# A change to a kernel

A Trainium2 kernel in raw Bass. Each change is traced through the code before it is run; then its result is given, and at the end why.

## The inputs

From the reference program:

~~~python
kernel_name = 'mk_hybrid_d1_jaxref_r8_807b40'
~~~

The reference program's inputs, by name, type and shape:

~~~text
L0_attn_a_x: float32 [2, 2048, 128]
L0_attn_a_w_qkv: float32 [128, 3072]
L0_attn_a_w_conv: float32 [16, 1, 13, 1]
L0_attn_a_w_fc: float32 [1024, 128]
L0_attn_a_b_fc: float32 [128]
L0_attn_b_W_attn: float32 [128, 384]
L0_attn_b_b_attn: float32 [384]
L0_attn_b_W_proj: float32 [128, 128]
L0_attn_b_b_proj: float32 [128]
L0_ffn_w_gate: float32 [352, 128]
L0_ffn_w_up: float32 [352, 128]
L0_ffn_w_down: float32 [128, 352]
~~~

## The kernel

This version passes the check below. Parts that the changes do not touch are left out, as marked.

~~~python
from contextlib import ExitStack
import concourse.bass as bass
from concourse import mybir
F32 = mybir.dt.float32
BF16 = mybir.dt.bfloat16
ALU = mybir.AluOpType
ACT = mybir.ActivationFunctionType
AX = mybir.AxisListType.X
P = 128
B, N = 2, 2048
NT = N // P
TILES = B * NT
# ... lines 13 to 17 left out
WO = 114
WI = WO + 2 * HALO
NW = 3
GRP = NW * WO
NG = -(-N // GRP)
NPAD = NG * GRP + 2 * HALO
HG = 4
U = HG * B
CH = H * DH // P
ITERS = 6
WN = NW * NG
LEAD = 2 * ITERS
F = 352
NWT = 6 * P + F
FK = (P, P, F - 2 * P)
BLK = 16
PN = TILES // 2
QN = TILES // 4
FILL = 4
HB, D = 16, 8
QD = 4
QW = QD * P
RG = 4
HR = HB // RG
VW = D + HR * D
RND = 4194304.0
RND_MIN = RND * (1.0 + 2.0 ** -7)
GATE_BANK, X_BANK, T_BANK, OUT_BANK = 0, 7, 5, 5
# ... lines 46 to 52 stand in the diff
          wg_d, wu_d, wd_d, eye_d, scaled_eye_d, tri_d, blockmask_d, headones_d, rowhead_d, valid_d, centre_d, out_d):
    with ExitStack() as ctx:
        def sb(name, shape, dt=F32):
            return ctx.enter_context(nc.sbuf_tensor(name, shape, dt))
        class Signals(dict):
            def __missing__(self, name):
                self[name] = ctx.enter_context(nc.semaphore(name))
                return self[name]
        s = Signals()
        def need(eng, name, value):
            if not (isinstance(value, int) and value <= 0):
                eng.wait_ge(s[name], value)
        X = sb("X", [P, TILES, P])
        eye_store = sb("eye", [P, P + 2])
        eye = eye_store[:, 0:P]
        stats = sb("stats", [P, TILES, 6])
        mv = sb("mv", [P, TILES, 2])
        ln = sb("ln", [P, 4, TILES])
        lnc = sb("lnc", [P, 5])
        one = lnc[:, 4:5]
        rstd, shift = ln[:, 1, :], ln[:, 3, :]
        arena = sb("arena", [P, HG * B * NG * GRP])
        used = [0]
        def part(n):
            used[0] += n
            return arena[:, used[0] - n:used[0]]
        AT = arena[:, :].rearrange("p (g n) -> p g n", g=HG)
        a_bd, aT_bd, wqkvT = (arena[:, k:k + n].rearrange("p (u c) -> p u c", c=P) for k, n in
# ... lines 81 to 147 left out
        xb = part(QW).rearrange("p (k c) -> p k c", c=P)
        xbT, eq, ek, qk = (part(QW) for _ in range(4))
# ... lines 150 to 155 left out
        state, ynT = ([part(P) for _ in range(2)] for _ in range(2))
        qbd = [t[:, :].rearrange("p (h t) -> p h t", t=QW) for t in (wqkv, qbd1)]
        vbd = [t[:, 0:QD * HB * VW].rearrange("p (k n) -> p k n", k=QD) for t in (early0, early1)]
        ps = ctx.enter_context(nc.psum_tensor("ps", [P, 8, 512], F32))
        psf = ps[:, :, :].rearrange("p a b -> p (a b)")
        def banks(k, n, width):
            return psf[:, k * 512:(k + n) * 512].rearrange("p (u n) -> p u n", n=width)
        def quad_banks(q):
            return banks(2 * (q % 2), 2, 2 * P)
        def pair_bank(g):
            return 4 + g % 4
        def unit(n):
            b, g = divmod(n, HG)
            return b, g, B * g + b
        def of_batch(t, b):
            return t.rearrange("p (g b) c -> p g b c", b=B)[:, :, b, :]
        def score_bank(w):
            return 2 if w < LEAD else 7
        def conv_bank(w):
            return 3 if w < LEAD - 2 else 4 + w % 2
        def ffn_tiles(p, n):
            return p * TILES + n
        def ffn_pairs(p, n):
            return p * PN + n
        def ffn_quads(p, n):
            return p * QN + n
        def x_bank(q):
# ... lines 183 to 188 stand in the diff
        @block.sync
        def _(sp):
            xv = x_d.rearrange("b (t p) c -> p (b t) c", p=P)
            def load_x(q):
                sp.dma_start(X[:, q * QD:(q + 1) * QD, :], xv[:, q * QD:(q + 1) * QD, :]).then_inc(s[f"x_loaded{q}"], 16)
            def load_qk(half):
                for k in range(2):
                    c = k * CH + half * CH // 2
                    sp.dma_start(wqkvT[:, c:c + CH // 2, :],
                                 wqkvT_d[c * P:(c + CH // 2) * P, :].rearrange("(c p) n -> p c n", p=P)).then_inc(s[f"qk_loaded{half}"], 16)
            load_x(0)
            sp.dma_start(eye_store[:, :], eye_d).then_inc(s["eye_loaded"], 16)
            load_x(1)
            load_x(2)
            load_qk(0)
            load_x(3)
            load_x(4)
            load_qk(1)
            for q in range(5, QN):
                load_x(q)
            sp.wait_ge(s["wn_zeroed"], 1)
            for j, w in enumerate((wg_d, wu_d)):
                sp.dma_start(wn[:, 3 * j * P:(3 * j + 2) * P].rearrange("p (c n) -> p c n", n=P),
                             w[0:2 * P, :].rearrange("(c p) n -> p c n", p=P)).then_inc(s["ffn_loaded"], 16)
                sp.dma_start(wn[0:FK[2], (3 * j + 2) * P:(3 * j + 3) * P], w[2 * P:F, :]).then_inc(s["ffn_loaded"], 16)
            sp.dma_start(wn[:, 6 * P:NWT], wd_d).then_inc(s["ffn_loaded"], 16)
            sp.dma_start(band[:, :, :], band_d).then_inc(s["band_loaded"], 16)
# ... lines 216 to 236 left out
        def _(g):
# ... lines 238 to 240 left out
            def ffn(p):
# ... lines 242 to 259 left out
                def step(r):
# ... lines 261 to 263 left out
                    if 0 <= r - 1 < PN:
# ... lines 265 to 324 left out
            def lin_cap(q, t, ready, done):
                g.wait_ge(s[ready], q + 1)
                nc.gpsimd.tensor_scalar(out=t, in0=t, scalar1=1.0, scalar2=0.0, op0=ALU.min, op1=ALU.max).then_inc(s[done], 1)
            def lin_qk(q):
                g.wait_ge(s["lin_kcum_done"], q + 1)
                need(g, "lin_den_done", q)
                tt(out=qk, in0=phq[q % 2], in1=kcum[q % 2], op=ALU.mult).then_inc(s["lin_qk_done"], 1)
            def lin_select(n):
                g.wait_ge(s["lin_raw_copied"], n + 1)
                need(g, "lin_num_done", n - 1)
                nc.gpsimd.affine_select(out=masked[n % 2][:, 8:16, :], in_=raw.rearrange("p (h t) -> p h t", t=P),
                                        pattern=[[0, 8], [1, P]], compare_op=ALU.is_ge, fill=0.0, base=0,
                                        channel_multiplier=-1).then_inc(s["lin_masked_pool"], 1)
            for n in range(TILES):
                if n % QD == 0 and n > 0:
                    layernorm_moments(1, n // QD - 1)
                if n in ATT_FILL:
                    step0(ATT_FILL[n])
            layernorm_moments(1, QN - 1)
            g.wait_ge(s["b_loaded"], 16 * 8)
            for r in range(PN + 3):
                step0(r)
                if r == 16:
                    lin_qk(0)
                finish0(r)
                if r == 15:
                    lin_cap(0, eq, "lin_eq_done", "lin_eq_capped")
# ... lines 352 to 358 stand in the diff
                q, phase = (n + 1) // QD + 1, (n + 1) % QD
# ... lines 360 to 371 stand in the diff
                if n in LIN_FILL:
                    step1(LIN_FILL[n])
            layernorm_moments(3, QN - 1)
            for r in range(PN + 3):
                step1(r)
        @block.scalar
        def _(a):
            act = nc.scalar.activation
            def held(name, value):
                a.wait_ge(s[name], value)
                a.nop(nofuse=True)
            def normalise_tiles(q):
                a.wait_ge(s["moment_step"], (q + 1) * QD)
                for t in range(q * QD, q * QD + 3):
                    last = act(XN[:, t, :], X[:, t, :], ACT.Identity, scale=rstd[:, t:t + 1], bias=shift[:, t:t + 1])
                last.then_inc(s["xn_act"], 1)
            def xnT_copy(q):
                b, t = divmod(q * QD, NT)
                a.wait_ge(s["xnT_done"], q + 1)
                act(xl[:, b, t // 2 * 4:t // 2 * 4 + 2 * QD].rearrange("p (t k) -> p t k", k=2), quad_banks(q)[:, :, P:P + 2],
                    ACT.Copy).then_inc(s["xl_copied"], 1)
                act(XNT[:, b, HALO + t * P:HALO + (t + QD) * P].rearrange("p (k c) -> p k c", c=P), quad_banks(q)[:, :, 0:P],
                    ACT.Copy).then_inc(s["xnT_copied"], 1)
            def product_copy(t, g):
                a.wait_ge(s["pairs_done"], g + 1)
                act(t[:, g % 4 * 4:g % 4 * 4 + 4, :], banks(pair_bank(g), 1, P), ACT.Copy).then_inc(s["pairs_copied_act"], 1)
            def g_copy(t, k, bank):
                a.wait_ge(s["g_done"], k + 1)
                act(t[:, :, k % 2 * HM // 2:(k % 2 + 1) * HM // 2].rearrange("p b (h m) -> p b h m", m=M),
                    ps[:, bank, :].rearrange("p (h b m) -> p b h m", b=B, m=M), ACT.Copy,
# ... lines 402 to 418 left out
            act(aT_bd[:, 0:4, :], banks(0, 1, P), ACT.Copy).then_inc(s["aT_copied"], 1)
            a.wait_ge(s["aT_summed"], 1)
            act(aT_bd[:, 4:8, :], banks(1, 1, P), ACT.Copy).then_inc(s["aT_copied"], 1)
            def weights_copy():
                a.wait_ge(s["wT_done"], 1)
                act(wguT[:, :].rearrange("p (g n) -> p g n", g=2), ps[:, 5:7, 0:F], ACT.Copy)
                act(wdT[:, 0:2, :], ps[:, 7, 0:2 * P].rearrange("p (c n) -> p c n", n=P), ACT.Copy)
                act(wdT[0:FK[2], 2, :], ps[0:FK[2], 7, 2 * P:3 * P], ACT.Copy).then_inc(s["wT_copied"], 1)
            weights_copy()
            def mh_copy(k):
                a.wait_ge(s["mh_done"], k + 1)
                act(Mh[:, CH * k:CH * (k + 1), :], banks(3 * k + 3, 2, P), ACT.Copy).then_inc(s["mh_copied"], 1)
            def newton_y(i, hf):
# ... lines 432 to 434 left out
                act(y[:, 4 * hf:4 * hf + 4, :], banks(hf, 1, P), ACT.Copy, scale=0.25 if i else small[:, 2:3]).then_inc(s["y_copied"], 1)
# ... lines 436 to 438 left out
            def att1_copy(w):
                a.wait_ge(s["conv_done"], w + 1)
                act(AT[:, :, w * WO:(w + 1) * WO], ps[:, conv_bank(w), 0:HG * WO].rearrange("p (g n) -> p g n", g=HG),
                    ACT.Copy).then_inc(s["conv_copied"], 1)
# ... lines 443 to 462 left out
            def att3_copies(n):
                for k in (1, 3):
                    a.wait_ge(s["p3T_done"], 4 * n + k + 1)
                    act(P3T[:, 4 * k:4 * k + 4, :], banks(5, 1, P), ACT.Copy).then_inc(s["p3T_copied_act"], 1)
            def att3_value(n):
                a.wait_ge(s["av_done"], n + 1)
                a.wait_ge(s["s3_recip"], n + 1)
                act(y3[:, unit(n)[2], :], ps[:, 6, 0:P], ACT.Copy, scale=m3[:, 2, n % B:n % B + 1]).then_inc(s["y3_done"], 1)
            def w3_copy(b, k):
                a.wait_ge(s["w3_done"], 3 * b + k + 1)
                act(of_batch((y3T, Fv, W3)[k], b), banks(W3_BANKS[b][k], 1, P), ACT.Copy).then_inc(s["w3_copied"], 1)
# ... lines 474 to 498 left out
            def ffn(p):
# ... lines 500 to 508 left out
                def xT_copy(q):
                    n = ffn_quads(p, q)
                    a.wait_ge(s["fx_T"], n + 1)
                    need(a, "f_up", ffn_tiles(p, (q - 1) * QD))
                    act(xT[q % 2], ps[:, x_bank(q), :].rearrange("p (k c) -> p k c", k=QD), ACT.Copy).then_inc(s["fx_T_copied"], 1)
# ... lines 514 to 518 left out
                def hT_copy(r):
                    n = ffn_pairs(p, r)
                    need(a, "f_down", n - 1)
                    for k in range(2):
                        a.wait_ge(s["fh_T"], 2 * n + k + 1)
                        act(hT[r % 2][:, k, :, :], ps[:, T_BANK + k, 0:3 * P].rearrange("p (c n) -> p c n", c=3),
                            ACT.Copy).then_inc(s["fh_T_copied"], 1)
                def down_copy(r):
                    n = ffn_pairs(p, r)
                    a.wait_ge(s["f_down"], n + 1)
                    act(X[:, 2 * r:2 * r + 2, :], ps[:, T_BANK + 1, 0:2 * P].rearrange("p (k c) -> p k c", k=2), ACT.Copy).then_inc(s["f_x_done"], 1)
                def offset_x(q):
                    n = ffn_quads(p, q)
                    a.wait_ge(s["fx_ratio"], n + 1)
                    need(a, "fx_grid", n)
                    act(xoff[:, :], ps[:, X_BANK, :], ACT.Square, scale=SQ).then_inc(s["fx_offset"], 1)
                    a.wait_ge(s["fx_offset"], 2 * n + 1)
                    act(xoff[:, :], xoff[:, :], ACT.Identity, bias=lnc[:, 3:4]).then_inc(s["fx_offset"], 1)
                def offset_h(r):
                    n = ffn_pairs(p, r)
                    a.wait_ge(s["fh_ratio"], n + 1)
                    need(a, "fh_grid", n - 1)
                    act(hoff[r % 2][:, :].rearrange("p (k n) -> p k n", k=2), up_banks(r), ACT.Square, scale=SQ).then_inc(s["fh_offset"], 1)
                    a.wait_ge(s["fh_offset"], 2 * n + 1)
                    act(hoff[r % 2][:, :], hoff[r % 2][:, :], ACT.Identity, bias=lnc[:, 3:4]).then_inc(s["fh_offset"], 1)
                def step(r):
                    q = (r + FILL) // 2
                    if 0 <= r + 1 < PN:
                        silu(2 * r + 2)
                    if 0 <= r - 2 < PN:
                        hT_copy(r - 2)
                    if 0 <= r + 1 < PN:
                        silu(2 * r + 3)
                    if r % 2 == 0 and 0 < q <= QN:
                        xT_copy(q - 1)
                    if r % 2 == 0 and q < QN:
                        offset_x(q)
                    if r % 2 and q + 1 < QN:
# ... lines 557 to 562 stand in the diff
            (step0, normalise0), (step1, normalise1) = ffn(0), ffn(1)
            def lin_norm(q):
                a.wait_ge(s["moment_step"], 2 * TILES + (q + 1) * QD)
                need(a, "lin_xT_done", q)
                for k in range(QD):
                    t = q * QD + k
                    last = act(xb[:, k, :], X[:, t, :], ACT.Identity, scale=rstd[:, t:t + 1], bias=shift[:, t:t + 1])
                last.then_inc(s["lin_xb_done"], 1)
# ... lines 571 to 581 stand in the diff
            def lin_pk(q):
                a.wait_ge(s["lin_pkT_done"], q + 1)
                need(a, "lin_state_added", lin_states((q - 1) * QD))
                act(pk[q % 2], ps[:, FRONT_A, :].rearrange("p (k c) -> p k c", c=P), ACT.Copy).then_inc(s["lin_pk_copied"], 1)
            def lin_spread(q):
                a.wait_ge(s["lin_rden_done"], q + 1)
                need(a, "lin_rdenT_done", q)
                act(rdenB.rearrange("p (k h i) -> p k h i", k=QD, i=D), rden.unsqueeze(3).broadcast_to([P, QD, HB, D]),
                    ACT.Copy).then_inc(s["lin_rden_spread"], 1)
            def lin_raw(n):
                a.wait_ge(s["lin_s23_done"], n + 1)
                need(a, "lin_masked_pool", n)
                act(raw.rearrange("p (a n) -> p a n", a=2), ps[:, SCORE_BANK + 2:SCORE_BANK + 4, :], ACT.Copy).then_inc(s["lin_raw_copied"], 1)
            def lin_yT(n):
                a.wait_ge(s["lin_num_done"], n + 1)
                need(a, "lin_proj_done", n - 1)
                act(ynT[n % 2], ps[:, NUM_BANK, 0:P], ACT.Copy).then_inc(s["lin_yT_copied"], 1)
            normalise0(0)
            for r in ATT_FILL.values():
                step0(r)
            a.wait_ge(s["b_loaded"], 16 * 8)
            for r in range(PN + 3):
                step0(r)
                if r == 11:
                    lin_norm(0)
# ... lines 607 to 637 stand in the diff
                    step1(LIN_FILL[n])
            for r in range(PN + 3):
                step1(r)
        @block.vector
        def _(v):
            tt, ts, stt = nc.vector.tensor_tensor, nc.vector.tensor_scalar, nc.vector.scalar_tensor_tensor
            reduce, copy, recip = nc.vector.tensor_reduce, nc.vector.tensor_copy, nc.vector.reciprocal
            def tile_stats(p, t):
                nc.vector.bn_stats(out=stats[:, t, :], in_=X[:, t, :]).then_inc(s["stats_raw"], 1)
                v.wait_ge(s["stats_raw"], p * TILES + t + 1)
                nc.vector.bn_aggr(out=mv[:, t, :], in_=stats[:, t, :]).then_inc(s["stats_done"], 1)
            def normalise_tile(q):
                v.wait_ge(s["moment_step"], (q + 1) * QD)
                t = q * QD + 3
                ts(out=XN[:, t, :], in0=X[:, t, :], scalar1=rstd[:, t:t + 1], scalar2=shift[:, t:t + 1],
                   op0=ALU.mult, op1=ALU.add).then_inc(s["xn_dve"], 1)
            def product_copy(t, g):
                v.wait_ge(s["pairs_done"], g + 1)
                copy(out=t[:, g % 4 * 4:g % 4 * 4 + 4, :], in_=banks(pair_bank(g), 1, P)).then_inc(s["pairs_copied_dve"], 1)
            for q in range(QN):
                v.wait_ge(s[f"x_loaded{q}"], 16)
                for t in range(q * QD, (q + 1) * QD):
                    tile_stats(0, t)
                if q > 0:
                    normalise_tile(q - 1)
            product_copy(kqM, 0)
            product_copy(kqM, 1)
            normalise_tile(QN - 1)
# ... lines 666 to 796 left out
            def ffn(p):
# ... lines 798 to 834 left out
                    v.wait_ge(s["f_up"], ffn_tiles(p, 2 * r + 2))
# ... lines 836 to 852 left out
                def step(r):
                    q = (r + FILL) // 2
                    x_new, x_old = r % 2 == 0 and q < QN, r % 2 == 1 and q < QN
                    if 0 <= r < PN:
# ... lines 857 to 861 left out
                    if 0 <= r < PN:
# ... lines 863 to 865 left out
                    if 0 <= r - 1 < PN:
                        move_h(r - 1)
                    if 0 <= r < PN:
# ... lines 869 to 871 left out
                    if 0 <= r < PN:
# ... lines 873 to 875 left out
                    if p == 0 and 0 <= r - 3 < PN:
# ... lines 877 to 879 left out
                    if 0 <= r < PN:
# ... lines 881 to 883 left out
            def lin_phi(q):
                v.wait_ge(s["lin_eq_capped"], q + 1)
                need(v, "lin_qk_done", q - 1)
                stt(out=phq[q % 2], in0=ps[:, FRONT_B, :], scalar=bias_qk[:, 2:3], in1=eq, op0=ALU.add,
                    op1=ALU.max).then_inc(s["lin_phq_done"], 1)
                v.wait_ge(s["lin_ek_capped"], q + 1)
                need(v, "lin_s23_done", (q - 1) * QD)
                stt(out=phk[q % 2], in0=ps[:, FRONT_A, :], scalar=bias_qk[:, 3:4], in1=ek, op0=ALU.add,
                    op1=ALU.max).then_inc(s["lin_phk_done"], 1)
            def lin_scan(q):
                v.wait_ge(s["lin_phk_done"], q + 1)
                need(v, "lin_qk_done", q - 1)
                fresh = q % (NT // QD) == 0
                if not fresh:
                    v.wait_ge(s["lin_kcum_done"], q)
                nc.vector.tensor_tensor_scan(out=kcum[q % 2], data0=one[:, 0:1].broadcast_to([P, QW]), data1=phk[q % 2],
                                             initial=0.0 if fresh else kcum[1 - q % 2][:, QW - 1:QW], op0=ALU.mult,
                                             op1=ALU.add).then_inc(s["lin_kcum_done"], 1)
            def lin_v(q):
                v.wait_ge(s["lin_v_done"], q + 1)
                need(v, "lin_num_done", (q - 1) * QD)
                need(v, "lin_state_added", lin_states((q - 1) * QD))
                tt(out=vbd[q % 2].rearrange("p k (h w) -> p k h w", w=VW)[:, :, :, 0:D],
                   in0=ps[:, FRONT_B, :].rearrange("p (k h j) -> p k h j", k=QD, j=D),
                   in1=bias_v[:, :].rearrange("p (h j) -> p h j", j=D).unsqueeze(1).broadcast_to([P, QD, HB, D]),
                   op=ALU.add).then_inc(s["lin_v_copied"], 1)
            def lin_den(q):
                v.wait_ge(s["lin_den_done"], q + 1)
                ts(out=den, in0=ps[:, FRONT_B, 0:QD * HB].rearrange("p (k h) -> p k h", h=HB), scalar1=1e-6, scalar2=None,
                   op0=ALU.add).then_inc(s["lin_den_copied"], 1)
# ... lines 914 to 923 stand in the diff
                last.then_inc(s["lin_qbd_done"], 1)
            def lin_mask(n):
                v.wait_ge(s["lin_s01_done"], n + 1)
                need(v, "lin_num_done", n - 1)
                tt(out=masked[n % 2][:, 0:8, :], in0=psf[:, SCORE_BANK * QW:(SCORE_BANK + 2) * QW].rearrange("p (h t) -> p h t", t=P),
                   in1=tri[:, :].unsqueeze(1).broadcast_to([P, 8, P]), op=ALU.mult).then_inc(s["lin_masked_dve"], 1)
            def lin_state(n):
                v.wait_ge(s["lin_state_added"], lin_states(n + 1))
                need(v, "lin_num_done", n)
                tt(out=state[(n + 1) % 2], in0=ps[:, STATE_BANK, 0:P], in1=blockmask[:, :], op=ALU.mult).then_inc(s["lin_state_copied"], 1)
            def lin_out(n):
                v.wait_ge(s["lin_proj_done"], n + 1)
                v.wait_ge(s["lin_bias_added"], n // QD + 1)
                tt(out=X[:, n, :], in0=ps[:, NUM_BANK, 0:P], in1=X[:, n, :], op=ALU.add).then_inc(s["lin_x_done"], 1)
            def lin_stats(n):
                v.wait_ge(s["lin_x_done"], n + 1)
                tile_stats(3, n)
            for n in range(TILES):
                v.wait_ge(s["bfc_added"], n // QD + 1)
                att_out(n)
                if n > 0:
                    v.wait_ge(s["att_x_done"], n)
                    tile_stats(1, n - 1)
                if n in ATT_FILL:
                    step0(ATT_FILL[n])
# ... lines 949 to 954 stand in the diff
                    v.wait_ge(s["vbd_zeroed"], 2)
                    ts(out=bias_qk[:, 2:4], in0=bias_qk[:, 0:2], scalar1=1.0, scalar2=None, op0=ALU.add).then_inc(s["lin_bias_qk"], 1)
                if r == 15:
                    v.wait_ge(s["lin_bias_qk"], 1)
                    lin_phi(0)
                if r == 16:
                    lin_scan(0)
# ... lines 962 to 989 stand in the diff
            lin_stats(TILES - 1)
            for r in range(PN + 3):
                step1(r)
        @block.tensor
        def _(pe):
            mm, tp = nc.tensor.matmul, nc.tensor.transpose
            pe.wait_ge(s["eye_loaded"], 16)
            def quad_transposes(q):
                need(pe, "xnT_copied", q - 1)
                need(pe, "xl_copied", q - 1)
                pe.wait_ge(s["xn_act"], q + 1)
                for k in range(QD):
                    if k == 3:
                        pe.wait_ge(s["xn_dve"], q + 1)
                    last = mm(quad_banks(q)[:, k, 0:P + 2], XN[:, q * QD + k, :], eye_store[:, :], start=True, stop=True)
                last.then_inc(s["xnT_done"], 1)
            def pair_products(k, half):
                need(pe, "pairs_copied_dve", 2 * half + 2 if k else 0)
                for c in range(4):
                    for r in range(2):
                        ch, rows = 4 * half + c, slice(DH * r, DH * r + DH)
                        last = mm(banks(pair_bank(2 * half + r), 1, P)[:, c, :], wqkvT[rows, (1 - k) * CH + ch, :],
                                  wqkvT[rows, k * CH + ch, :], start=True, stop=True)
                        if c == 3:
                            last.then_inc(s["pairs_done"], 1)
            def landmark_products(t, bank, half):
                for k in range(8):
# ... lines 1017 to 1046 left out
            for u in range(U):
                last = tp(banks(0, 2, P)[:, u, :], a_bd[:, u, :], eye[:, :])
            last.then_inc(s["aT_done"], 1)
            pe.wait_ge(s["w_quant"], 1)
            for g in range(2):
                for c in range(3):
                    tp(ps[:, 5 + g, c * P:c * P + FK[c]], wq[0:FK[c], (3 * g + c) * P:(3 * g + c + 1) * P],
                       eye[0:FK[c], 0:FK[c]])
            for c in range(3):
                last = tp(ps[0:FK[c], 7, c * P:(c + 1) * P], wq[:, 6 * P + c * P:6 * P + c * P + FK[c]], eye[:, :])
            last.then_inc(s["wT_done"], 1)
            pe.wait_ge(s["sums_done"], 1)
            for k in range(2):
                last = mm(ps[0:1, 2, k * P:(k + 1) * P], small[:, k:k + 1], eye[:, :], start=True, stop=True)
# ... lines 1061 to 1132 left out
            def att3_transposes(n):
                pe.wait_ge(s["s3_exp"], n + 1)
                for k in range(4):
                    need(pe, "p3T_copied_act" if k % 2 else "p3T_copied_dve", 2 * n + k // 2)
                    for t in range(4):
                        last = tp(banks(4 + k % 2, 1, P)[:, t, :], P3[:, (4 * k + t) * P:(4 * k + t + 1) * P], eye[:, :])
# ... lines 1139 to 1147 left out
            def w3_turn(b):
                pe.wait_ge(s["y3_done"], HG * (b + 1))
                need(pe, "w3_copied", 3 * b)
                for g in range(HG):
                    last = tp(banks(W3_BANKS[b][0], 1, P)[:, g, :], y3[:, B * g + b, :], eye[:, :])
# ... lines 1153 to 1201 left out
            def ffn(p):
                def x_transposes(q, r):
                    n = ffn_quads(p, q)
                    pe.wait_ge(s["fx_quant"], n + 1)
                    need(pe, "fh_T_copied", 2 * ffn_pairs(p, min(max(r - 1, 0), PN)))
                    for k in range(QD):
                        last = tp(ps[:, x_bank(q), k * P:(k + 1) * P], xquant[:, k, :], eye[:, :])
# ... lines 1209 to 1218 left out
                def h_transposes(r):
# ... lines 1220 to 1223 left out
                    for k in range(2):
                        if k == 1:
                            need(pe, "f_x_done", n)
                        for c in range(3):
                            last = tp(ps[0:FK[c], T_BANK + k, c * P:(c + 1) * P], hquant[r % 2][:, k, c * P:c * P + FK[c]], eye[:, :])
                        last.then_inc(s["fh_T"], 1)
                def down_mms(r):
                    n = ffn_pairs(p, r)
                    pe.wait_ge(s["fh_T_copied"], 2 * n + 2)
                    for k in range(2):
                        for c in range(3):
                            last = mm(ps[:, T_BANK + 1, k * P:(k + 1) * P], hT[r % 2][0:FK[c], k, c, :], wdT[0:FK[c], c, :],
                                      start=(c == 0), stop=False)
                        last = mm(ps[:, T_BANK + 1, k * P:(k + 1) * P], eye[:, :], X[:, 2 * r + k, :], start=False, stop=True)
                    last.then_inc(s["f_down"], 1)
                def step(r):
                    q = (r + FILL) // 2
                    if 0 <= r + 1 < PN:
                        gate(2 * r + 3)
                    if r % 2 == 0 and 0 < q <= QN:
                        x_transposes(q - 1, r)
                    if 0 <= r + 1 < PN:
                        up(2 * r + 2)
                        up(2 * r + 3)
                    if 0 <= r - 2 < PN:
                        down_mms(r - 2)
                    if 0 <= r + 2 < PN:
                        gate(2 * r + 4)
                    if 0 <= r - 1 < PN:
                        h_transposes(r - 1)
                return step
# ... lines 1255 to 1268 stand in the diff
                for k in range(QD):
                    last = mm(ps[:, FRONT_B, k * P:(k + 1) * P], xbT[:, k * P:(k + 1) * P], wattn[:, 2 * P:3 * P], start=True, stop=True)
                last.then_inc(s["lin_v_done"], 1)
                pe.wait_ge(s["lin_phk_done"], q + 1)
                for k in range(QD):
                    last = tp(ps[:, FRONT_A, k * P:(k + 1) * P], phk[q % 2][:, k * P:(k + 1) * P], eye[:, :])
                last.then_inc(s["lin_pkT_done"], 1)
            def lin_den_mms(q):
                pe.wait_ge(s["lin_qk_done"], q + 1)
                pe.wait_ge(s["lin_v_copied"], q + 1)
                for k in range(QD):
                    last = mm(ps[:, FRONT_B, k * HB:(k + 1) * HB], qk[:, k * P:(k + 1) * P], headones[:, :], start=True, stop=True)
                last.then_inc(s["lin_den_done"], 1)
            def lin_rdenT(q):
                pe.wait_ge(s["lin_rden_spread"], q + 1)
                pe.wait_ge(s["lin_pk_copied"], q + 1)
                for k in range(QD):
                    last = tp(ps[:, FRONT_A, k * P:(k + 1) * P], rdenB[:, k * P:(k + 1) * P], eye[:, :])
                last.then_inc(s["lin_rdenT_done"], 1)
            def lin_scores(n):
                q, k = divmod(n, QD)
                pe.wait_ge(s["lin_qbd_done"], q + 1)
                need(pe, "lin_masked_dve", n)
                for r in range(RG):
                    if r == 2:
                        need(pe, "lin_raw_copied", n)
                    last = mm(ps[:, SCORE_BANK + r, :].rearrange("p (h t) -> p h t", t=P), phk[q % 2][32 * r:32 * r + 32, k * P:(k + 1) * P],
# ... lines 1296 to 1299 left out
            def lin_attend(n):
# ... lines 1301 to 1307 left out
                pe.wait_ge(s["lin_masked_dve"], n + 1)
                pe.wait_ge(s["lin_masked_pool"], n + 1)
                for j in range(HR):
                    for r in range(RG):
                        w = r * HR * VW + 32 * j
                        last = mm(ps[32 * r:32 * r + 32, NUM_BANK, 0:P], vbd[q % 2][:, k, w:w + 32], masked[n % 2][:, r * HR + j, :],
                                  start=fresh and j == 0, stop=j == HR - 1, skip_group_check=True)
                last.then_inc(s["lin_num_done"], 1)
            def lin_state_mm(n):
                q, k = divmod(n, QD)
                pe.wait_ge(s["lin_pk_copied"], q + 1)
                need(pe, "lin_state_copied", lin_states(n))
                mm(ps[:, STATE_BANK, 0:P], pk[q % 2][:, k, :], vbd[q % 2][:, k, :].rearrange("p (h w) -> p h w", w=VW)[:, :, 0:D],
                   start=n % NT == 0, stop=True, skip_group_check=True).then_inc(s["lin_state_added"], 1)
            def lin_proj(n):
                pe.wait_ge(s["lin_yT_copied"], n + 1)
                mm(ps[:, NUM_BANK, 0:P], ynT[n % 2], wproj[:, :], start=True, stop=True).then_inc(s["lin_proj_done"], 1)
            for n in range(TILES):
                if n == 2:
                    w3_fold(1)
                if n == 4:
                    w3_last(1)
                if n % NT == 0:
                    pe.wait_ge(s["w3_copied"], 3 * (n // NT + 1))
                att_out(n)
                if n in ATT_FILL:
                    step0(ATT_FILL[n])
            pe.wait_ge(s["b_loaded"], 16 * 8)
# ... lines 1336 to 1356 stand in the diff
                front = q < TILES // QD
# ... lines 1358 to 1376 stand in the diff
                if r == 1:
                    pe.wait_ge(s["lin_x_done"], TILES)
                step1(r)
_OUT = (B, N, P)
def kernel(**inputs):
    import numpy as np
    import concourse.bacc as bacc
    from concourse.bass_utils import run_bass_kernel_spmd
    w = {k: np.ascontiguousarray(a) for k, a in inputs.items()}
    qkv = w["L0_attn_a_w_qkv"]
    taps = w["L0_attn_a_w_conv"].reshape(H, KW)
    band = np.zeros((WI, H, WO), taps.dtype)
    for t in range(KW):
        for m in range(WO):
            band[m + t, :, m] = taps[:, t]
    eye = np.eye(P, dtype=np.float32)
    token = np.arange(NG * NW)[None, :] * WO - HALO + np.arange(WI)[:, None]
    blockmask = np.kron(np.eye(HB), np.ones((D, D)))
    headones = np.kron(np.eye(HB), np.ones((D, 1)))
    rowhead = np.tile(np.kron(np.eye(HR), np.ones((D, 1))), (RG, 1))
    arrays = {
        "x": w["L0_attn_a_x"], "wqkvT": np.ascontiguousarray(qkv.T), "band": band,
        "wfc": w["L0_attn_a_w_fc"], "bfc": w["L0_attn_a_b_fc"], "wattn": w["L0_attn_b_W_attn"],
        "battn": w["L0_attn_b_b_attn"], "wproj": w["L0_attn_b_W_proj"], "bproj": w["L0_attn_b_b_proj"],
        "wg": w["L0_ffn_w_gate"], "wu": w["L0_ffn_w_up"], "wd": w["L0_ffn_w_down"],
        "eye": np.concatenate([eye, np.kron(np.eye(2, dtype=np.float32), np.ones((SEG, 1), np.float32))], axis=1),
        "scaled_eye": np.stack([7 * eye, 15 * eye, 13 * eye], axis=1),
        "tri": np.triu(np.ones((P, P), np.float32)), "blockmask": blockmask.astype(np.float32),
        "headones": headones.astype(np.float32), "rowhead": rowhead.astype(np.float32),
        "centre": np.eye(WI, WO, -HALO, dtype=np.float32),
# ... lines 1407 to 1415 left out
~~~

## The check

Each version is built for the chip and then run in the instruction-level simulator with its race detector on. The run must end, and the outputs must be finite and agree with the reference within bounds. A version can fail by a data race, a semaphore race, a deadlock, NaN or inf, wrong values, a read of memory that it has not written, or a refusal by the build. The simulator fills memory that was never written with NaN and refuses most reads of bytes that still belong to an earlier tile.

## Change 1, to the kernel above

~~~diff
--- before.py
+++ after.py
@@ -46,7 +46,7 @@
 W3_BANKS = ((0, 1, 2), (3, 0, 1))
 FRONT_A, FRONT_B, SCORE_BANK, STATE_BANK, NUM_BANK = 7, 0, 1, 5, 6
 ATT_FILL = {13: -4, 19: -3, 25: -2, 31: -1}
-LIN_FILL = {28: -4, 29: -3, 30: -2, 31: -1}
+LIN_FILL = {27: -4, 28: -3, 29: -2, 30: -1}
 TIE = 1.0 - 2.0 ** -23
 SQ = (RND / 6.0) ** 0.5
 def build(nc, x_d, wqkvT_d, band_d, wfc_d, bfc_d, wattn_d, battn_d, wproj_d, bproj_d,
@@ -183,6 +183,8 @@
             return T_BANK if q > 0 else GATE_BANK
         def up_banks(r, start=0, width=F):
             return ps[:, 1 + 2 * (r % 2):3 + 2 * (r % 2), start:start + width]
+        def turn_bank(q):
+            return FRONT_B if q == 1 else FRONT_A
         def lin_states(n):
             return n - n // NT if n > 0 else 0
         block = ctx.enter_context(nc.Block())
@@ -352,7 +354,9 @@
                     lin_cap(0, ek, "lin_ek_done", "lin_ek_capped")
                 if r == 16:
                     lin_bias(0)
+            lin_cap(1, eq, "lin_eq_done", "lin_eq_capped")
             lin_select(0)
+            lin_cap(1, ek, "lin_ek_done", "lin_ek_capped")
             layernorm_moments(2, QN - 1)
             lin_bias(1)
             for n in range(TILES):
@@ -360,12 +364,12 @@
                 if n + 1 < TILES:
                     lin_select(n + 1)
                 if q < TILES // QD:
-                    if phase == 1:
+                    if phase == 0:
                         lin_cap(q, eq, "lin_eq_done", "lin_eq_capped")
                         lin_cap(q, ek, "lin_ek_done", "lin_ek_capped")
-                    if phase == 2:
+                    if phase == 1:
                         lin_qk(q)
-                    if phase == 3 and q + 1 < TILES // QD:
+                    if phase == 2 and q + 1 < TILES // QD:
                         lin_bias(q + 1)
                 if n % QD == 1 and n > QD:
                     layernorm_moments(3, n // QD - 1)
@@ -557,6 +561,8 @@
                         normalise(q + 1)
                     if 0 <= r < PN:
                         offset_h(r)
+                    if p == 0 and r == PN + 1:
+                        lin_spread(0)
                     if 0 <= r - 2 < PN:
                         down_copy(r - 2)
                 return step, normalise
@@ -571,11 +577,12 @@
             def lin_xbT(q):
                 a.wait_ge(s["lin_xT_done"], q + 1)
                 need(a, "lin_v_done", q)
-                act(xbT, ps[:, FRONT_A, :], ACT.Copy).then_inc(s["lin_xbT_copied"], 1)
-            def lin_exps(q):
+                act(xbT, ps[:, turn_bank(q), :], ACT.Copy).then_inc(s["lin_xbT_copied"], 1)
+            def lin_exp_q(q):
                 a.wait_ge(s["lin_q_done"], q + 1)
                 need(a, "lin_phq_done", q)
                 act(eq, ps[:, FRONT_B, :], ACT.Exp, bias=bias_qk[:, 0:1]).then_inc(s["lin_eq_done"], 1)
+            def lin_exp_k(q):
                 a.wait_ge(s["lin_k_done"], q + 1)
                 need(a, "lin_phk_done", q)
                 act(ek, ps[:, FRONT_A, :], ACT.Exp, bias=bias_qk[:, 1:2]).then_inc(s["lin_ek_done"], 1)
@@ -607,31 +614,35 @@
                 if r == 14:
                     lin_xbT(0)
                 if r == 15:
-                    lin_exps(0)
+                    lin_exp_q(0)
+                    lin_exp_k(0)
                     lin_norm(1)
                 if r == 16:
                     lin_pk(0)
-                if r == 17:
-                    lin_spread(0)
+            lin_xbT(1)
+            lin_exp_q(1)
             lin_raw(0)
-            lin_xbT(1)
+            lin_exp_k(1)
             for n in range(TILES):
                 q, phase = (n + 1) // QD + 1, (n + 1) % QD
                 if n + 1 < TILES:
                     lin_raw(n + 1)
                 if q < TILES // QD:
                     if phase == 0:
-                        lin_xbT(q)
-                    if phase == 1:
-                        lin_exps(q)
-                    if phase == 2:
+                        lin_exp_q(q)
+                        lin_exp_k(q)
+                    if phase == 1 and n > 0:
                         lin_pk(q)
+                    if phase == 3 and q + 1 < TILES // QD:
+                        lin_xbT(q + 1)
                 lin_yT(n)
-                if q + 1 < TILES // QD and phase == 3:
+                if n == 0:
+                    lin_pk(q)
+                if q + 1 < TILES // QD and phase == 1:
                     lin_norm(q + 1)
                 if q < TILES // QD and phase == 2:
                     lin_spread(q)
-                if n == 27:
+                if n == 26:
                     a.wait_ge(s["lin_qn_done"], QN)
                     normalise1(0)
                 if n in LIN_FILL:
@@ -914,10 +925,11 @@
                 v.wait_ge(s["lin_den_copied"], q + 1)
                 need(v, "lin_rden_spread", q)
                 recip(out=rden, in_=den).then_inc(s["lin_rden_done"], 1)
-            def lin_qbd(q):
+            def lin_qn(q):
                 v.wait_ge(s["lin_rdenT_done"], q + 1)
                 need(v, "lin_num_done", (q - 1) * QD)
                 tt(out=qn[q % 2], in0=ps[:, FRONT_A, :], in1=phq[q % 2], op=ALU.mult).then_inc(s["lin_qn_done"], 1)
+            def lin_qbd(q):
                 v.wait_ge(s["lin_qn_done"], q + 1)
                 for h in range(HR):
                     last = ts(out=qbd[q % 2][:, h, :], in0=qn[q % 2], scalar1=rowhead[:, h:h + 1], scalar2=None, op0=ALU.mult)
@@ -949,6 +961,9 @@
             v.wait_ge(s["att_x_done"], TILES)
             tile_stats(1, TILES - 1)
             for r in range(PN + 3):
+                if r == PN + 2:
+                    lin_qn(0)
+                    lin_qbd(0)
                 step0(r)
                 if r == 14:
                     v.wait_ge(s["b_loaded"], 16 * 8)
@@ -962,28 +977,31 @@
                     lin_v(0)
                 if r == 17:
                     lin_den(0)
-                if r == 18:
-                    lin_qbd(0)
             lin_mask(0)
             for n in range(TILES):
                 q, phase = (n + 1) // QD + 1, (n + 1) % QD
                 if n > 0:
                     lin_out(n - 1)
+                if q < TILES // QD and phase == 3:
+                    lin_qn(q)
                 if n + 1 < TILES:
                     lin_mask(n + 1)
                 if n > 0:
                     lin_stats(n - 1)
                 if q < TILES // QD and phase == 3:
                     lin_qbd(q)
+                if q < TILES // QD and (phase == 0 or n == 0):
+                    lin_phi(q)
                 if q < TILES // QD and phase == 1:
-                    lin_phi(q)
+                    lin_scan(q)
+                    if n > 0:
+                        lin_v(q)
                 if q < TILES // QD and phase == 2:
-                    lin_scan(q)
-                    lin_v(q)
+                    lin_den(q)
                 if (n + 1) % NT:
                     lin_state(n)
-                if q < TILES // QD and phase == 2:
-                    lin_den(q)
+                if n == 0:
+                    lin_v(q)
                 if n in LIN_FILL:
                     step1(LIN_FILL[n])
             lin_out(TILES - 1)
@@ -1255,14 +1273,16 @@
             step0, step1 = ffn(0), ffn(1)
             def lin_transposes(q):
                 pe.wait_ge(s["lin_xb_done"], q + 1)
-                need(pe, "lin_qn_done", q)
+                need(pe, "lin_den_copied" if q == 1 else "lin_qn_done", q)
                 for k in range(QD):
-                    last = tp(ps[:, FRONT_A, k * P:(k + 1) * P], xb[:, k, :], eye[:, :])
+                    last = tp(ps[:, turn_bank(q), k * P:(k + 1) * P], xb[:, k, :], eye[:, :])
                 last.then_inc(s["lin_xT_done"], 1)
-            def lin_qk_mms(q):
+            def lin_q_mm(q):
                 pe.wait_ge(s["lin_xbT_copied"], q + 1)
                 need(pe, "lin_den_copied", q)
                 mm(ps[:, FRONT_B, :], wattn[:, 0:P], xbT, start=True, stop=True).then_inc(s["lin_q_done"], 1)
+            def lin_k_mm(q):
+                need(pe, "lin_qn_done", q)
                 mm(ps[:, FRONT_A, :], wattn[:, P:2 * P], xbT, start=True, stop=True).then_inc(s["lin_k_done"], 1)
             def lin_v_mms(q):
                 pe.wait_ge(s["lin_phq_done"], q + 1)
@@ -1336,21 +1356,24 @@
             for r in range(PN + 3):
                 if r < 2:
                     pe.wait_ge(s["att_x_done"], TILES - 1 + r)
+                if r == 17:
+                    lin_den_mms(0)
                 step0(r)
                 if r == 13:
                     pe.wait_ge(s["fx_moved"], ffn_quads(0, QN))
                     lin_transposes(0)
                 if r == 14:
                     pe.wait_ge(s["f_silu"], ffn_tiles(0, TILES))
-                    lin_qk_mms(0)
+                    lin_q_mm(0)
+                    lin_k_mm(0)
                 if r == 15:
                     lin_v_mms(0)
-                if r == 17:
-                    lin_den_mms(0)
             lin_rdenT(0)
+            lin_transposes(1)
+            lin_q_mm(1)
             pe.wait_ge(s["fh_moved"], ffn_pairs(0, PN))
             lin_scores(0)
-            lin_transposes(1)
+            lin_k_mm(1)
             pe.wait_ge(s["f_x_done"], PN)
             for n in range(TILES):
                 q, phase = (n + 1) // QD + 1, (n + 1) % QD
@@ -1358,19 +1381,25 @@
                 if n + 1 < TILES:
                     lin_scores(n + 1)
                 if front and phase == 0:
-                    lin_transposes(q)
-                if front and phase == 1:
-                    lin_qk_mms(q)
+                    lin_q_mm(q)
+                    lin_k_mm(q)
+                if front and phase == 1 and n > 0:
+                    lin_v_mms(q)
                 if front and phase == 2:
-                    lin_v_mms(q)
-                if front and phase == 3:
-                    lin_rdenT(q)
+                    lin_den_mms(q)
+                if front and phase == 3 and q + 1 < TILES // QD:
+                    lin_transposes(q + 1)
                 lin_attend(n)
                 if (n + 1) % NT:
                     lin_state_mm(n)
+                if n == 0:
+                    lin_v_mms(q)
+                lin_proj(n)
                 if front and phase == 2:
-                    lin_den_mms(q)
-                lin_proj(n)
+                    lin_rdenT(q)
+                if n == TILES - 2:
+                    pe.wait_ge(s["lin_masked_dve"], TILES)
+                    pe.wait_ge(s["lin_raw_copied"], TILES)
                 if n in LIN_FILL:
                     step1(LIN_FILL[n])
             for r in range(PN + 3):
~~~

### Trace

1. The hunks, in order.
   - `LIN_FILL` moves each `step1` fill one trip earlier, to n = 27..30.
   - `turn_bank(q)` is new: bank 0 for q = 1, otherwise bank 7.
   - Pool: `lin_cap(1, ...)` goes before the loop, and caps, `lin_qk` and `lin_bias` each move one phase earlier.
   - ACT: `lin_spread(0)` goes into `step0(17)`, the exps are split, and xbT, exp, pk and norm get new phases. The `normalise1(0)` wait moves to n = 26.
   - DVE: `lin_qn` is split from `lin_qbd`, both for q = 0 run before `step0(18)`, and phi, scan, v and den are shifted.
   - PE: q and k matmuls are split, `lin_den_mms(0)` goes before `step0(17)`, and `lin_transposes(1)` and `lin_q_mm(1)` go before `lin_scores(0)`. Two waits are added at n = 30.

2. Constants: TILES 32, QD 4, QN 8, PN 16; r runs 0..18. In the loops q = (n+1)//4+1 and phase = (n+1)%4, so n = 0 is q 1 phase 1 and n = 26 is q 7 phase 3.

3. Can q = 0 lock up around r = 16..18? PE `lin_den_mms(0)` waits `lin_qk_done` 1 (Pool at r = 16, after DVE `lin_scan(0)` at r = 16) and `lin_v_copied` 1 (DVE at r = 16). The printed guards leave only `down_mms(15)` in PE `step0(17)`, which neither producer needs. ACT `step0(17)` runs `hT_copy(15)`, then `lin_spread(0)`, then `down_copy(15)`. The spread waits `lin_rden_done`, from DVE at r = 17 after `step0(17)`. That DVE step's only printed live branch is r-3 = 14, while `down_copy(14)` was in ACT step 16. PE `down_mms(15)` needs only `hT_copy(15)`, ahead of the spread. The chain ends.

4. DVE at r = 18: `lin_qn(0)` waits `lin_rdenT_done` 1. PE reaches `lin_rdenT(0)` after steps 17 and 18 and needs spread 1 and pk 1, both from ACT with no need of DVE `step0(18)`. `lin_qbd` keeps its own wait on `lin_qn_done`, so the same-engine read of `qn` is held by a semaphore.

5. Is `lin_spread`, called inside ACT `ffn`, defined in time? `step0` is first called after `def lin_spread`, and the name is a closure in the same function. It resolves.

6. Bank 0 at q = 1. `lin_transposes(1)` waits `lin_den_copied` 1, so the den read is over. `lin_xbT(1)` reads bank 0, and `lin_q_mm(1)` overwrites it only after `lin_xbT_copied` 2. `xb` comes from `lin_norm(1)` at r = 15, guarded by `lin_xT_done`. `xbT` is rewritten after `lin_v_done` 1, which follows k(0) on PE.

7. Bank 7 at q = 1. `lin_k_mm(1)` needs `lin_qn_done` 1, after the qn(0) read of `lin_rdenT(0)`. ACT order is xbT(1), exp_q(1), raw(0), exp_k(1); PE order is transposes(1), q(1), scores(0), k(1). Pool order is cap eq, select(0), cap ek. The orders agree, so no cycle. `layernorm_moments(2, 7)` needs DVE `step0(18)`, which waits `f_x_done` only, on the visible branch.

8. Trip n = 0.
   - PE: scores(1), attend(0), state(0), v_mms(1), proj(0).
   - DVE: mask(1), phi(1), scan(1), state(0), v(1). Phi waits `lin_eq_capped` 2 and `lin_ek_capped` 2, both issued by Pool before its loop.
   - ACT: raw(1), yT(0), pk(1), norm(2). Pk comes after yT: `lin_pkT_done` 2 comes from v_mms(1), after attend(0), and attend(0) needs nothing from pk(1) on a printed line.
   - Pool: select(1), qk(1), on `lin_kcum_done` 2.
   
   All close.

9. Trip n = 1: den_mms(1) waits `lin_qk_done` 2 and `lin_v_copied` 2, both from trip 0. DVE den(1) gives rden, ACT spread(1) follows yT(1), and PE rdenT(1) follows proj(1) with `lin_pk_copied` 2. PE, having issued proj(1), holds nothing that ACT still needs.

10. Trip n = 2: PE scores(3), then transposes(2) on `lin_qn_done` 2. DVE does out(1), whose proj(1) is issued, then qn(1), on the rdenT(1) of trip 1. ACT raw(3), then xbT(2), on `lin_xT_done` 3 and `lin_v_done` 2. Bank 7 goes rdenT, qn read, transposes, xbT read, each joined by a count.

11. Trip n = 3 (q 2, phase 0): scores(4) needs `lin_qbd_done` 2, from DVE trip 2. q_mm(2) waits `lin_xbT_copied` 3 and `lin_den_copied` 2; k_mm(2) follows it on PE, so bank 7 is free of the xbT read. Exps, caps, then phi(2): `phk[0]` is rewritten after `lin_s23_done` 4, `phq[0]` after `lin_qk_done` 1 and, on DVE, after qn(0).

12. Trip n = 4: v_mms(2) waits `lin_phq_done` 3, so bank 0 is read out. v(2) into `vbd[0]` needs `lin_num_done` 4 and `lin_state_added` 4, both reached at PE n = 3. pk(2) needs the same 4. norm(3) needs `lin_xT_done` 3. bias(3) comes at Pool n = 5; its waits are left out, but norm(3) is already issued at n = 4. At the batch seam (q = 5, n = 16) `lin_states(16)` is 15, and 15 state matmuls have been issued.

13. Tail, banks. Front 7 ends with qn(7) on DVE at n = 26; `normalise1(0)` on ACT waits `lin_qn_done` 8. The n = 27 fill uses bank 7 only after that read. At n = 29 `x_transposes(0, -2)` writes bank 0; den(7) was read at n = 25 and PE has since waited on the spread made from it.

14. Fill r = -1 now lands at n = 30 and issues `up(0)`, `up(1)` into banks 1 and 2, where scores(31) sits unread. Does anything protect it? `pe.wait_ge(s["lin_masked_dve"], TILES)` and `pe.wait_ge(s["lin_raw_copied"], TILES)` precede `step1`. mask(31) is DVE n = 30, needing `lin_num_done` 30; raw(31) is ACT n = 30, needing select(30). Neither needs later PE work, so the waits finish and cover all four score banks.

15. With r = -1 ahead of attend(31), ACT does silu(0) and silu(1) before yT(31), and PE does gate(1), the ups and gate(2) before attend(31). The silus need gates 0 and 1 only. Attend(31) uses bank 6, and bank 5 is touched by the FFN first at r = 0, after the loop. Whether the silu, `xquant` or `hoff` buffers share arena bytes with `masked`, `vbd` or `phk` is decided in left-out lines; no printed line shows a shared range.

16. New operands: `lin_xbT` reads a 512-column bank from ACT and the matmuls stay within one bank; Pool gets no PSUM operand. Nothing is illegal.

17. Weighing: no printed line gives a cycle or an unordered pair. The riskiest access is the up matmuls at n = 30 over the unread scores of tile 31, closed by the two added waits; next is the turn through bank 0, closed by `lin_den_copied` and `lin_xbT_copied`. The remaining risk is buffer sharing in unseen lines for the earlier fills. The forecast is a pass.

Verdict before the run: it passes the check (chance of passing: 80 in 100).

### Result

The version passed the check. It also gave the right result on a Trainium2 chip.

## Why change 1 passed

A near version failed with a data race:

~~~text
PsumBankConflict: PSUM bank conflict (core 0): PE WRITE(ps) and the earlier DVE READ(ps) both use PSUM bank 1, partitions 0-31, and nothing orders them: the earlier instruction is DVE instruction #873 and engine PE is only synchronized with DVE instructions through #872.
Prior Instruction I-4353 : DVE TensorTensor wait:S[lin_num_done]>=30 out=[dt.float32@arena_set+9728:[[16416, 128], [1, 1024]]] in=[dt.float32@ps_set+512:[[4096, 128], [1, 1024]], dt.float32@XN_set+768:[[4096, 128], [0, 8], [1, 128]]] op=AluOpType.mult  update:S[lin_masked_dve]++1
[cut]
~~~

From that version to this one:

~~~diff
--- before.py
+++ after.py
@@ -1398,4 +1398,7 @@
                 if front and phase == 2:
                     lin_rdenT(q)
+                if n == TILES - 2:
+                    pe.wait_ge(s["lin_masked_dve"], TILES)
+                    pe.wait_ge(s["lin_raw_copied"], TILES)
                 if n in LIN_FILL:
                     step1(LIN_FILL[n])
~~~

The tightest place is trip n = 30. `LIN_FILL = {27: -4, 28: -3, 29: -2, 30: -1}` puts `step1(-1)` there, and its `up(2 * r + 2)` and `up(2 * r + 3)` write through `up_banks`, whose banks for r = 0 are 1 and 2. At that point PE has issued `lin_scores(31)` into banks 1 to 4, and `lin_mask(31)` on DVE and `lin_raw(31)` on ACT may still be reading them. Before the change r = -1 ran at n = 31, after `lin_attend(31)`, which waits `lin_masked_dve` and `lin_masked_pool` at 32; those covered both reads.

The two added waits replace that: `pe.wait_ge(s["lin_masked_dve"], TILES)` and `pe.wait_ge(s["lin_raw_copied"], TILES)`.

The near version lacks the added `if` with its two waits. Its message names a PE write and the DVE read with `wait:S[lin_num_done]>=30` and `update:S[lin_masked_dve]++1`, on PSUM bank 1. A wait of n - 1 = 30 makes that read `lin_mask(31)`. The writing instruction is cut, so `up` of tile 0 is likely, by the code. The rule comes from the message and the PSUM skill page: accesses by two engines to one bank and quadrant must be ordered. `lin_raw(31)` reads banks 3 and 4, which by `up_banks` these two ups do not write, so the run does not show that the ACT wait is needed.

The trace in hindsight. Step 14 decided it: it names the unread scores of tile 31 and the two waits, and the near version's message confirms the DVE half. Step 15 left the sharing of arena bytes to unseen lines, and step 12 left the waits of `lin_bias` there; the pass settles both for the simulator. The right result on a chip shows no harm in that run. Steps 3 and 7 leaned on printed guards of partly hidden `step` bodies, and the pass bears them out.

To carry over. When a software-pipelined fill moves one trip earlier, list the PSUM banks it writes and check that every other engine's pending read of those banks is waited for before it, since the wait that covered them may now come after.
